# A change to a kernel

A Trainium2 kernel in raw Bass. Each change is traced through the code before it is run; then its result is given, and at the end why.

## The inputs

From the reference program:

~~~python
kernel_name = 'mk_decoder_postln_d2_seqx_r8_6c9b68'
~~~

The reference program's inputs, by name, type and shape:

~~~text
x: float32 [64, 128, 128]
fside_BxSxS_0: float32 [64, 128, 128]
ctx_1024: float32 [64, 120, 128]
L0_attn_wq: float32 [128, 1024]
L0_attn_wk: float32 [128, 1024]
L0_attn_wv: float32 [128, 1024]
L0_attn_wo: float32 [1024, 128]
L0_attn_q_norm_w: float32 [1024]
L0_attn_k_norm_w: float32 [1024]
L0_xattn_Wq: float32 [128, 128]
L0_xattn_bq: float32 [128]
L0_xattn_Wk: float32 [128, 128]
L0_xattn_bk: float32 [128]
L0_xattn_Wv: float32 [128, 128]
L0_xattn_bv: float32 [128]
L0_xattn_Wp: float32 [128, 128]
L0_xattn_bp: float32 [128]
L0_ffn_gate_w: float32 [128, 8]
L0_ffn_ew1: float32 [8, 128, 256]
L0_ffn_ew2: float32 [8, 128, 256]
L0_ffn_ew3: float32 [8, 256, 128]
L0_ffn_sw1: float32 [128, 256]
L0_ffn_sw2: float32 [128, 256]
L0_ffn_sw3: float32 [256, 128]
L1_attn_w_qkv: float32 [128, 384]
L1_attn_w_out: float32 [128, 128]
L1_xattn_Wq: float32 [128, 512]
L1_xattn_Wk: float32 [128, 512]
L1_xattn_Wv: float32 [128, 512]
L1_xattn_Wo: float32 [512, 128]
L1_xattn_bo: float32 [128]
L1_ffn_w_gate: float32 [512, 128]
L1_ffn_w_up: float32 [512, 128]
L1_ffn_w_down: float32 [128, 512]
~~~

## The kernel

This version passes the check below. Parts that the changes do not touch are left out, as marked.

~~~python
from contextlib import ExitStack
import numpy as np
import concourse.bass as bass
from concourse import mybir
F32 = mybir.dt.float32
BF16 = mybir.dt.bfloat16
U32 = mybir.dt.uint32
ALU = mybir.AluOpType
ACT = mybir.ActivationFunctionType
AX = mybir.AxisListType
P = 128
CTX = 120
WH = 8
NH = 16
HD = P // NH
EXPERTS = 8
# ... lines 17 to 26 left out
        self.slot, self.ring, self.count = r % ring, ring, count
# ... lines 28 to 37 left out
    def done(self, per=1, part=None):
        return self.p * (self.ring * per) + (self.slot * per + (per if part is None else part))
    def landed(self):
        return self.p * 16 + 16
def need(eng, sem, value):
    if not isinstance(value, int) or value > 0:
        eng.wait_ge(sem, value)
def looped(at):
    return not isinstance(at.p, int)
def keep_awake(pe, bank, weights, moving, times):
    for _ in range(times):
        pe.matmul(bank, weights, moving, start=True, stop=True)
# ... lines 50 to 57 left out
class Core:
# ... lines 59 to 62 left out
    def sb(self, name, shape, dtype=F32, ctx=None):
        count = int(np.prod(shape[1:]))
        if ctx is None or count >= 64 or dtype == U32:
            return (ctx or self.ctx).enter_context(self.nc.sbuf_tensor(name, shape, dtype))
        part = self.small[:, self.taken:self.taken + count]
        self.taken += count
        return part if len(shape) == 2 else part.rearrange("p (a b) -> p a b", a=shape[1])
# ... lines 70 to 75 left out
    def passed(self, last=False):
# ... lines 77 to 84 left out
def allocate(K):
    K.SS = K.ctx.enter_context(K.nc.psum_tensor("psS", [P, 2048], F32))
    K.S = [K.SS[:, 0:1024], K.SS[:, 1024:2048]]
    K.T = K.ctx.enter_context(K.nc.psum_tensor("psT", [P, 1024], F32))
    K.W = [K.T[:, 0:512], K.T[:, 512:1024]] + [K.ctx.enter_context(K.nc.psum_tensor(f"psW{i}", [P, 512], F32))[:] for i in (2, 3)]
    K.pr = [K.sb(f"pr{i}", [P, 1024]) for i in range(4)]
# ... lines 91 to 97 stand in the diff
    K.emptied = K.ctx.enter_context(K.nc.semaphore("emptied"))
    K.zeros = K.sb("zeros", [P, 2, P])
    K.blank = K.sb("blank", [P, BLANKS, ROW])
    K.half = K.sb("half", [P, 2])
    K.eps = K.sb("eps", [P, 1])
    K.Mself = K.sb("Mself", [P, WH * P])
    K.Nself = K.sb("Nself", [P, WH * P])
    K.Gram = K.sb("Gram", [P, 2 * P])
    K.wide = K.sb("wide", [P, 3, 4 * P])
    K.wideo = K.sb("wideo", [P, 4, P])
    K.xw = K.sb("xw", [P, 4, P])
    K.xb = K.sb("xb", [P, 2])
    K.rowb = K.sb("rowb", [P, 3, P])
    K.rw = K.sb("rw", [P, 6, P])
    K.gate = K.sb("gate", [P, EXPERTS])
    K.e1 = K.sb("e1", [P, EXPERTS + 1, HID])
    K.e2 = K.sb("e2", [P, EXPERTS + 1, HID])
    K.e3 = K.sb("e3", [P, EXPERTS + 1, 2, P])
    K.tg = K.sb("tg", [P, INNER], BF16)
    K.tu = K.sb("tu", [P, INNER], BF16)
    K.td = K.sb("td", [P, 4, P], BF16)
    K.tmean = K.sb("tmean", [P, 3])
    K.tstep = K.sb("tstep", [P, 3])
def set_up(K, D):
    nc = K.nc
    with ExitStack() as ctx:
# ... lines 124 to 127 left out
        qk = K.sb("qk", [P, WH], F32, ctx)
# ... lines 129 to 132 left out
        banks = [K.S[0][:, 0:512], K.S[0][:, 512:1024], K.S[1][:, 0:512], K.S[1][:, 512:1024]] + K.W
        cols = lambda j: slice(j * P, (j + 1) * P)
        with nc.Block() as block:
            @block.sync
            def _(sp):
                sp.dma_start(wT[:, 0, :], D["t_wq"]).then_inc(w_in[0], 16)
                sp.dma_start(wT[:, 1, :], D["t_wk"]).then_inc(w_in[1], 16)
                for n, name in enumerate(("L0_attn_q_norm_w", "L0_attn_k_norm_w")):
                    sp.dma_start(qkw[:, n, :], D[name].rearrange("(h e) -> e h", e=P),
                                 allow_slow_non_contiguous=True).then_inc(norms_in, 16)
                sp.dma_start(K.ident[:], D["c_ident"]).then_inc(norms_in, 16)
# ... lines 144 to 160 left out
            def _(dve):
                dve.wait_ge(norms_in, 48)
                dve.tensor_copy(K.identb[:], K.ident[:])
                dve.tensor_tensor(qk[:], qkw[:, 0, :], qkw[:, 1, :], ALU.mult).then_inc(made, 1)
                dve.wait_ge(w_in[0], 16)
                dve.wait_ge(made, 1)
                for h in range(WH):
                    dve.tensor_scalar(wTs[:, cols(h)], wT[:, 0, cols(h)], qk[:, h:h + 1], None, ALU.mult).then_inc(made, 1)
# ... lines 169 to 217 left out
def attend_window(K, D, tag, x_dram, out_dram, nseq):
    nc = K.nc
    ring = 4
    GROUPS, KEYS, PLACE = 4, 48, 64
# ... lines 222 to 229 left out
    K.taken = 0
    with ExitStack() as ctx:
        def sb(name, shape, dtype=F32):
            return K.sb(tag + name, shape, dtype, ctx)
# ... lines 234 to 245 left out
        pr = K.pr
        nmax = [sb(f"nmax{i}", [P, WH]) for i in range(2)]
        tot = [sb(f"tot{i}", [P, WH]) for i in range(ring)]
        inv = [sb(f"inv{i}", [P, WH]) for i in range(ring)]
        pT = [sb(f"pT{i}", [P, 4 * P]) for i in range(2)]
# ... lines 251 to 263 left out
        S_ps, Y_ps, pT_ps, out_ps = sem("S_ps"), sem("Y_ps"), sem("pT_ps"), sem("out_ps")
        xM_sb, Y_sb, exped = sem("xM_sb"), sem("Y_sb"), sem("exped")
        sT_sb, pT_sb, squared, scaled = sem("sT_sb"), sem("pT_sb"), sem("squared"), sem("scaled")
        biased, maxed, inverted, summed = sem("biased"), sem("maxed"), sem("inverted"), sem("summed")
# ... lines 268 to 275 left out
        heads = lambda t: t[:, 0:WH * PLACE].rearrange("p (h k) -> p h k", k=PLACE)[:, :, 0:KEYS]
        group = lambda g: slice(32 * g, 32 * g + 32)
        with nc.Block() as block:
            @block.sync
            def _(sp):
                def step(c):
# ... lines 282 to 293 left out
                    if c.live and not looped(c):
                        for dst, src in late[3 * c.n:3 * c.n + 3] if c.n < 12 else ():
                            sp.dma_start(dst, src, allow_slow_non_contiguous=True).then_inc(late_in, 16)
# ... lines 297 to 299 left out
                    if l.live:
# ... lines 301 to 303 left out
                        own = x_dram[l.n].rearrange("(g k) d -> k g d", k=32)
                        for at in (0, PLACE):
                            sp.dma_start(near[l.slot][at + BEFORE:at + KEYS, :, :], own).then_inc(near_in[l.slot], 16)
                            sp.dma_start(near[l.slot][at:at + BEFORE, 1:GROUPS, :],
                                         own[32 - BEFORE:32, 0:GROUPS - 1, :]).then_inc(near_in[l.slot], 16)
                pipeline(sp, step, ring, nseq, *span)
                for dst, src in late[36:]:
                    sp.dma_start(dst, src, allow_slow_non_contiguous=True).then_inc(late_in, 16)
# ... lines 312 to 317 left out
            def _(pe):
                pe.wait_ge(cleared, CLEARED)
                def step(c):
# ... lines 321 to 344 left out
                    if b.live:
# ... lines 346 to 348 left out
                        for h in range(WH):
                            for i in range(GROUPS):
# ... lines 351 to 354 left out
                                if h == WH - 1:
                                    last.then_inc(S_ps, 1)
# ... lines 357 to 366 left out
                    if g.live:
                        need(pe, scaled, g.done())
                        pe.transpose(inputs[:, P:2 * P], xs[g.slot % 2][:], K.ident[:]).then_inc(sT_ps, 1)
                    if t.live:
# ... lines 371 to 373 left out
                        for i in range(GROUPS):
                            for k in range(2):
                                rows = slice(PLACE * k, PLACE * k + KEYS)
# ... lines 377 to 385 left out
            def _(act):
# ... lines 387 to 396 left out
                def exps(e, some):
                    if e.live:
# ... lines 399 to 404 left out
                        if some[-1] == WH - 1:
                            last.then_inc(exped, 1)
# ... lines 407 to 417 left out
            def _(dve):
                for i in range(ring):
                    dve.memset(sT[i][:, 0:BEFORE], 0.0).then_inc(cleared, 1)
                    dve.memset(pr[i][:, 0:WH * PLACE].rearrange("p (h k) -> p h k", k=PLACE)[:, :, KEYS:], 0.0).then_inc(cleared, 1)
                    for at in (0, PLACE):
                        dve.memset(near[i][at:at + BEFORE, 0, :], 0.0).then_inc(cleared, 1)
                def step(c):
# ... lines 425 to 427 left out
                    if t.live:
                        need(dve, Y_ps, (t - 2).done(2))
                        need(dve, pT_ps, t.done())
                        dve.tensor_copy(pT[t.slot % 2][:], turns[:]).then_inc(pT_sb, 1)
# ... lines 432 to 463 left out
                    if b.live:
                        need(dve, biased, b.done())
                        need(dve, exped, (b - 2).done())
                        dve.tensor_reduce(nmax[b.slot % 2][:], heads(pr[b.slot]), AX.X, ALU.max, negate=True).then_inc(maxed, 1)
# ... lines 468 to 508 left out
def attend_pairs(K, D, tag, x_dram, out_dram, nseq):
    nc = K.nc
    ring = 4
    J, DH = 4, 64
# ... lines 513 to 519 left out
    K.taken = 0
    with ExitStack() as ctx:
        def sb(name, shape, dtype=F32):
            return K.sb(tag + name, shape, dtype, ctx)
# ... lines 524 to 531 left out
        pr = K.pr
        nmax = [sb(f"nmax{i}", [P, WH]) for i in range(2)]
        tot = [sb(f"tot{i}", [P, WH]) for i in range(ring)]
        inv = [sb(f"inv{i}", [P, WH]) for i in range(ring)]
        pT = [sb(f"pT{i}", [P, WH * P]) for i in range(2)]
# ... lines 537 to 563 left out
        in_ps, proj_ps, S_ps, pT_ps, O_ps, V_ps, out_ps = (sem(n) for n in (
# ... lines 565 to 569 left out
        exped, tanhed, maxed, inverted, weighed = (sem(n) for n in (
# ... lines 571 to 579 left out
        cols = lambda j: slice(j * P, (j + 1) * P)
        rows = lambda half: slice(DH * half, DH * half + DH)
        def place(j, half):
            return (4 * half + j) * P
        with nc.Block() as block:
# ... lines 585 to 604 left out
            def _(pe):
                keep_awake(pe, W3, K.ident[:], K.wide[:, 0, :], 2)
                def step(c):
# ... lines 608 to 637 left out
                    if b.live:
                        need(pe, qk_sb, b.done(2))
                        need(pe, exped, (b - 1).done(2))
                        for j in range(J):
                            for half in range(2):
# ... lines 643 to 645 left out
                                if j == J - 1:
                                    last.then_inc(S_ps, 1)
# ... lines 648 to 672 left out
                    if a.live:
                        need(pe, x_in[a.slot], a.landed())
                        pe.transpose(W2[:, 0:P], x[a.slot][:], K.ident[:]).then_inc(in_ps, 1)
                    if n.live:
                        need(pe, xround, n.done(XR))
                        pe.transpose(W2[:, turned_x], xr[n.slot % 2][:], K.ident[:]).then_inc(xqT_ps, 1)
# ... lines 679 to 696 left out
            def _(act):
                def exps(b, places):
# ... lines 699 to 704 left out
                    for i in places:
                        last = act.activation(pr[b.slot][:, i * P:i * P + CTX], S0[:, i * P:i * P + CTX], ACT.Exp,
                                              bias=nmax[b.slot % 2][:, i:i + 1], accum_out=tot[b.slot][:, i:i + 1])
                        if i % 4 == 3:
                            last.then_inc(exped, 1)
                def step(c):
                    a, m, b, t, n, f, r = c + 3, c + 1, c, c - 3, c - 4, c - 5, c - 6
                    if t.live:
                        need(act, pT_ps, t.done(2))
                        need(act, O_ps, (t - 2).done(2))
                        act.copy(pT[t.slot % 2][0:CTX, inner:], W1[0:CTX, :]).then_inc(pT_sb[1], 1)
# ... lines 716 to 745 left out
            def _(dve):
                def step(c):
# ... lines 748 to 792 left out
                    if t.live:
                        need(dve, O_ps, (t - 2).done(2))
                        need(dve, pT_ps, t.done(2, 1))
                        dve.tensor_copy(pT[t.slot % 2][0:CTX, 0:inner], W0[0:CTX, :]).then_inc(pT_sb[0], 1)
# ... lines 797 to 800 left out
                    if n.live:
# ... lines 802 to 806 left out
                        dve.tensor_reduce(g[:, 0:1], xo[n.slot][:], AX.X, ALU.max, apply_absolute_value=True).then_inc(xround, 1)
# ... lines 808 to 815 left out
                    if b.live:
                        need(dve, S_ps, b.done(2))
                        need(dve, exped, (b - 2).done(2))
                        dve.tensor_reduce(nmax[b.slot % 2][:], S0[:].rearrange("p (h k) -> p h k", h=WH)[:, :, 0:CTX],
                                          AX.X, ALU.max, negate=True).then_inc(maxed, 1)
# ... lines 821 to 834 left out
                    if f.live:
                        need(dve, zround, f.done(ZR, 3))
                        dve.tensor_reduce(s[:, 1:2], z[:], AX.X, ALU.max, apply_absolute_value=True).then_inc(zround, 1)
                pipeline(dve, step, ring, nseq, *span)
            @block.gpsimd
            def _(pool):
                K.clear(pool)
                def weigh(w, half):
                    for i in range(4 * half, 4 * half + 4):
                        last = pool.tensor_scalar(pr[w.slot][:, i * P:i * P + CTX], pr[w.slot][:, i * P:i * P + CTX],
# ... lines 845 to 880 left out
def attend_narrow(K, D, tag, x_dram, out_dram, nseq):
    nc = K.nc
    units, G, J = 2, 4, 4
    part_rows = K.results[0:3 * nseq * P, :].rearrange("(i p a) d -> i p a d", p=P, a=3)
    ring, uring, ucount = 4, 4 * units, nseq * units
    behind = 2
    K.taken = 0
    def heads(j):
        return [(2 * j + i, m) for i in range(2) for m in range(J)]
    def item(u):
        return At(u.p, u.slot // units, ring, nseq)
    def bank(x):
        return looped(x) or 0 <= x.n < nseq + 2 + behind
    with ExitStack() as ctx:
        def sb(name, shape, dtype=F32):
            return K.sb(tag + name, shape, dtype, ctx)
# ... lines 897 to 908 left out
        qk = [sb(f"qk{i}", [P, 2 * P]) for i in range(ring)]
        spun = [sb(f"spun{i}", [P, 2, 2 * P]) for i in range(2)]
        Qm = [sb(f"Qm{i}", [P, J * P]) for i in range(2)]
        Vx = [sb(f"Vx{i}", [P, NH * 32 + 32]) for i in range(ring)]
        pr = K.pr
        nmax = [sb(f"nmax{i}", [P, 8]) for i in range(4)]
# ... lines 915 to 919 left out
        pT = [sb(f"pT{i}", [P, 1024]) for i in range(2)]
# ... lines 921 to 933 left out
        shared_ps, proj_ps, S_ps, pT_ps, O_ps, inv_ps = (sem(n) for n in (
            "shared_ps", "proj_ps", "S_ps", "pT_ps", "O_ps", "inv_ps"))
        shared_sb, invT_sb, oT_sb = (sem(n) for n in ("shared_sb", "invT_sb", "oT_sb"))
        pT_sb = [sem("pT_sb0"), sem("pT_sb1")]
        exped, halves, spun_sb, maxed, inverted, spread = (sem(n) for n in (
            "exped", "halves", "spun_sb", "maxed", "inverted", "spread"))
        summed, counted, meaned, normed = (sem(n) for n in ("summed", "counted", "meaned", "normed"))
        cleared, masked, eased, lnroot = sem("cleared"), sem("masked"), sem("eased"), sem("lnroot")
        W = K.W
        span = (-4 * units, 2 * ring * units, (nseq - 3) // ring * ring * units, (nseq + behind + 2) * units)
        wq, wk, wv, wout = (K.rw[:, n, :] for n in (0, 1, 2, 5))
        rows = lambda g: slice(32 * g, 32 * g + 32)
        with nc.Block() as block:
# ... lines 947 to 967 left out
            def _(pe):
                keep_awake(pe, W[3][:], K.ident[:], K.wide[:, 0, :], 8)
                pe.wait_ge(cleared, ring)
                def turn_sums(r):
                    if r.live and r.slot % units == units - 1:
                        k = item(r)
                        need(pe, spread, k.done())
                        pe.transpose(W[3][:, P:2 * P], invx[k.slot % 2][:], K.ident[:]).then_inc(inv_ps, 1)
                def turn_half(t, half):
                    if t.live:
                        need(pe, exped, t.done(2, half + 1))
                        need(pe, pT_sb[half], (t - 1).done())
                        for n in range(4):
                            last = pe.transpose(W[half][:, n * P:(n + 1) * P],
                                                pr[t.slot % 4][:, (4 * half + n) * P:(4 * half + n + 1) * P], K.ident[:])
                        last.then_inc(pT_ps, 1)
                def step(u):
                    t, j, i = u - 2, u.slot % units, item(u)
                    b, a = i + 1, i + 2
                    turn_half(t, 0)
                    if j == 0 and b.live:
                        need(pe, shared_sb, b.done())
                        for n, w in enumerate((wq, wk, K.rw[:, 3, :], K.rw[:, 4, :])):
                            last = pe.matmul(W[2][:, n * P:(n + 1) * P], w, xT[b.slot][:], start=True, stop=True)
                        last.then_inc(proj_ps, 1)
                    if j == units - 1 and bank(a):
# ... lines 994 to 1003 left out
                            last = pe.matmul(W[2][:, P:2 * P], xT[b.slot][:], wv, start=True, stop=True)
                        if a.live:
                            need(pe, pnormed, a.done())
                            last = pe.transpose(W[2][:, 2 * P:3 * P], x[a.slot][:], K.ident[:])
# ... lines 1008 to 1017 stand in the diff
                        for m in range(J):
                            for half in range(2):
                                g = 2 * j + half
                                last = pe.matmul(K.S[u.slot % 2][:, 512 * half + m * P:512 * half + (m + 1) * P],
                                                 Qm[i.slot % 2][rows(g), m * P:(m + 1) * P], qk[i.slot][rows(g), P:2 * P],
                                                 start=False, stop=(m == J - 1))
                                if m == J - 1:
                                    last.then_inc(S_ps, 1)
                    if t.live:
                        k, tj = item(t), t.slot % units
                        need(pe, pT_sb[0], t.done())
                        need(pe, pT_sb[1], t.done())
                        need(pe, oT_sb, (k - 1).done())
                        for n, (g, m) in enumerate(heads(tj)):
                            h = J * g + m
                            last = pe.matmul(W[3][rows(m), 0:P], Vx[k.slot][:, 32 * h:32 * h + 32],
                                             pT[t.slot % 2][:, n * P:(n + 1) * P], start=(g == 0), stop=(g == G - 1))
                            if n >= 4:
                                last.then_inc(O_ps, 1)
                pipeline(pe, step, uring, ucount, *span)
                keep_awake(pe, K.S[0][:, 0:512], K.ident[:], K.wide[:, 0, :], 5)
            @block.scalar
            def _(act):
                def step(u):
                    e, t = u - 1, u - 2
                    if e.live:
                        need(act, maxed, e.done())
# ... lines 1045 to 1047 left out
                    for n, (g, m) in enumerate(heads((u.slot - 1) % units)):
                        if t.live and n == 4:
                            need(act, O_ps, (t - 2).done(J))
                            need(act, pT_ps, t.done(2))
                            act.copy(pT[t.slot % 2][:, 512:1024], W[1][:]).then_inc(pT_sb[1], 1)
                        if e.live:
                            cols = slice(n * P, (n + 1) * P)
                            at = G * m + g
                            last = act.activation(pr[e.slot % 4][:, cols], K.S[e.slot % 2][:, cols], ACT.Exp,
                                                  bias=nmax[e.slot % 4][:, n:n + 1], accum_out=tot[k.slot][:, at:at + 1])
                            if n % 4 == 3:
                                last.then_inc(exped, 1)
                pipeline(act, step, uring, ucount, *span)
            @block.vector
            def _(dve):
                for i in range(ring):
                    dve.memset(Vx[i][:], 0.0).then_inc(cleared, 1)
                dve.wait_ge(cleared, ring)
                def step(u):
                    t, j, i = u - 2, u.slot % units, item(u)
                    b, a = i + 1, i + 2
                    if t.live:
                        need(dve, O_ps, (t - 2).done(J))
                        need(dve, pT_ps, t.done(2, 1))
                        dve.tensor_copy(pT[t.slot % 2][:, 0:512], W[0][:]).then_inc(pT_sb[0], 1)
                        if j == units - 1:
                            k = item(t)
                            need(dve, exped, t.done(2))
# ... lines 1076 to 1084 left out
                    if r.live and r.slot % units == units - 1:
# ... lines 1086 to 1092 left out
                    if j == units - 1 and bank(a):
# ... lines 1094 to 1101 left out
                        if b.live:
                            need(dve, O_ps, (b - 4).done(units * J))
                            dve.tensor_copy(Vx[b.slot][:].rearrange("p (g r) -> p g r", g=G)[:, :, 0:P].rearrange(
                                "p g (m a) -> p g m a", a=32)[:, :, :, 0:HD],
                                W[2][:, P:2 * P].rearrange("p (g m d) -> p g m d", g=G, m=J))
# ... lines 1107 to 1114 left out
                    q = i + 3
                    if q.live and j == 0:
                        need(dve, pjoined, q.done())
                        dve.bn_stats(pstats[q.slot % 2][:], whole[q.slot % 2][:]).then_inc(pcounted, 1)
                        need(dve, pcounted, q.done())
                        need(dve, peased, (q - 2).done())
                    if u.live:
                        need(dve, S_ps, u.done(2))
                        need(dve, exped, (u - 4).done(2))
                        src = K.S[u.slot % 2][:].rearrange("p (n k) -> p n k", k=P)
                        dve.tensor_reduce(nmax[u.slot % 4][:], src, AX.X, ALU.max, negate=True).then_inc(maxed, 1)
                    if q.live and j == 0:
                        dve.bn_aggr(pmv[q.slot % 2][:], pstats[q.slot % 2][:]).then_inc(pmeaned, 1)
                pipeline(dve, step, uring, ucount, *span)
            @block.gpsimd
            def _(pool):
                K.clear(pool)
                def step(u):
                    j, i = u.slot % units, item(u)
                    b, q, l, k, o = i + 1, i + 3, i + 4, i + (-1), i + (-behind)
                    if j == 0:
                        if b.live:
                            need(pool, halves, b.done(2))
                            need(pool, S_ps, (b - 4).done(2 * units))
                            s = b.slot % 2
                            pool.tensor_tensor(qk[b.slot][:], spun[s][:, 0, :], spun[s][:, 1, :], ALU.add).then_inc(spun_sb, 1)
                            need(pool, spun_sb, b.done())
                            need(pool, S_ps, (b - 2).done(2 * units))
                            pool.tensor_tensor(Qm[s][:].rearrange("p (j q) -> p j q", j=J),
                                               qk[b.slot][:, 0:P].rearrange("p (j q) -> p j q", j=1).to_broadcast([P, J, P]),
                                               K.quadmask[:].rearrange("p (j q) -> p j q", q=1).to_broadcast([P, J, P]),
                                               ALU.mult).then_inc(masked, 1)
                        return
                    s, z = q.slot % 2, o.slot % 2
                    if k.live:
                        need(pool, inverted, k.done())
                        need(pool, inv_ps, (k - 2).done())
                        pool.tensor_tensor(invx[k.slot % 2][:].rearrange("p (h d) -> p h d", h=NH),
                                           inv[k.slot % 2][:].rearrange("p (h a) -> p h a", a=1).to_broadcast([P, NH, HD]),
# ... lines 1154 to 1190 left out
def attend_keys_major(K, D, tag, x_dram, routed, nseq):
    nc = K.nc
    ring = 4
    G, J, R = 4, 4, 4
    gain = HD ** -0.5
    sizes = (CTX, P)
    places = (slice(0, CTX), slice(CTX, CTX + P))
    S = [K.SS[:, 512 * i:512 * i + 512] for i in range(3)]
    T = [K.T[:, 0:512], K.T[:, 512:1024], K.SS[:, 1536:2048]]
    turn = (0, 1, 2, 0, 1, 2, 0, 1)
    before = (6, 7, 5, 0, 1, 2, 3, 4)
    W0, W1 = K.W[2], K.W[3]
    K.taken = 0
    with ExitStack() as ctx:
        def sb(name, shape, dtype=F32):
            return K.sb(tag + name, shape, dtype, ctx)
# ... lines 1207 to 1213 left out
        Qm = [sb(f"Qm{i}", [P, J * P]) for i in range(ring)]
        Vx = [sb(f"Vx{i}", [P, 2, G, P]) for i in range(ring)]
        PT = K.pr
        nmax = [sb(f"nmax{i}", [P, G * J]) for i in range(2)]
# ... lines 1218 to 1241 left out
        in_ps, proj_ps, S_ps, nb_ps, T_ps, ctx_ps, O_ps, Ot_ps, oT_ps, y_ps = (sem(n) for n in (
            "in_ps", "proj_ps", "S_ps", "nb_ps", "T_ps", "ctx_ps", "O_ps", "Ot_ps", "oT_ps", "y_ps"))
        in_sb, qk_sb, v_sb, nb_sb, exped, O_sb, oT_sb = (sem(n) for n in (
            "in_sb", "qk_sb", "v_sb", "nb_sb", "exped", "O_sb", "oT_sb"))
        cleared, ready, masked, put_ctx, split, maxed = (sem(n) for n in (
# ... lines 1247 to 1254 left out
        rows = lambda g: slice(32 * g, 32 * g + 32)
# ... lines 1256 to 1270 left out
        with nc.Block() as block:
# ... lines 1272 to 1301 left out
            def _(pe):
# ... lines 1303 to 1305 left out
                def scores(c, r):
# ... lines 1307 to 1325 left out
                    for n in range(2):
# ... lines 1327 to 1333 left out
                        if c.live:
                            pe.matmul(to[:, 256:256 + CTX + P], Qm[c.slot][rows(g), P * j0 + P:P * j0 + 2 * P],
                                      xf[c.slot][rows(g), every], start=True, stop=True).then_inc(S_ps, 1)
                def weigh(t, ck):
# ... lines 1338 to 1345 left out
                    for j in range(J):
                        for g in range(G):
                            cols = slice(0, P) if j < 3 else slice(P, 2 * P)
# ... lines 1349 to 1353 left out
                def step(c):
# ... lines 1355 to 1372 left out
                    if a.live:
                        need(pe, x_in[a.slot], a.p * 32 + 32)
                        pe.transpose(W0[:, 0:P], x[a.slot][:], K.ident[:]).then_inc(in_ps, 1)
# ... lines 1376 to 1385 left out
                    if n.live:
                        need(pe, scaled, n.done(2))
                        pe.transpose(W0[:, 384:512], O[n.slot % 2][:], K.ident[:]).then_inc(oT_ps, 1)
# ... lines 1389 to 1391 left out
                    if o.live:
                        need(pe, O_sb, o.done())
                        pe.transpose(W1[:, 2 * P:3 * P], OT[o.slot % 2][:, 0:P], K.ident[:])
                        pe.transpose(W1[:, 3 * P:4 * P], OT[o.slot % 2][:, P:2 * P], K.ident[:]).then_inc(Ot_ps, 1)
# ... lines 1396 to 1410 left out
            def _(act):
                act.wait_ge(ready, 2)
                def exps(c, r):
                    t, k, ck, _, _, _ = round_of(c, r)
                    if t.live:
                        need(act, O_ps if ck == 1 else ctx_ps, (t - 1).done(G))
                        for n in range(2):
                            need(act, T_ps, t.done(2 * R, 2 * k + 1 + n))
                            act.activation(PT[k][0:sizes[ck], 512 * n:512 * n + 512], T[turn[2 * r + n]][0:sizes[ck], :],
                                           ACT.Exp).then_inc(exped, 1)
# ... lines 1421 to 1447 left out
            def _(dve):
# ... lines 1449 to 1456 left out
                def maxima(c, r):
                    _, _, _, _, sg, j0 = round_of(c, r)
                    if c.live:
                        need(dve, split, (c - 2).done(5))
                        for n in range(2):
                            need(dve, S_ps, c.done(2 * R, 2 * r + n + 1))
                            src = S[turn[2 * r + n]].rearrange("p (j k) -> p j k", j=2)[:, :, 0:CTX + P]
                            dve.tensor_reduce(nmax[c.slot % 2][:, J * sg[n] + j0:J * sg[n] + j0 + 2], src, AX.X, ALU.max,
                                              negate=True).then_inc(maxed, 1)
                def step(c):
# ... lines 1467 to 1477 left out
                    if n.live:
# ... lines 1479 to 1482 left out
                        dve.tensor_tensor(d[:, :, 3, :], second[:, :, 0:HD],
                                          r[:, :, 3:4].to_broadcast([P, G, HD]), ALU.mult).then_inc(scaled, 1)
# ... lines 1485 to 1589 left out
def experts_sparse(K, D, tag, routed, nseq):
# ... lines 1591 to 1601 left out
    K.taken = 0
    with ExitStack() as ctx:
        def sb(name, shape, dtype=F32):
            return K.sb(tag + name, shape, dtype, ctx)
# ... lines 1606 to 1615 left out
        both = sb("both", grid, BF16)
# ... lines 1617 to 1628 left out
        earlier = sb("earlier", [nseq, nseq, EXPERTS], BF16)
# ... lines 1630 to 1637 left out
        xbT = [sb(f"xbT{i}", [P, P]) for i in range(ring)]
        bth = [sb(f"bth{i}", [P, T]) for i in range(2)]
        bgh = sb("bgh", [P, T])
        bgu = [sb(f"bgu{i}", [P, 2, P]) for i in range(2)]
# ... lines 1642 to 1648 stand in the diff
        gating, exped, sums_ps, rank_ps = (sem(n) for n in ("gating", "exped", "sums_ps", "rank_ps"))
        placed, owned, relabelled = sem("placed"), sem("owned"), sem("relabelled")
        scattered = [sem(f"scattered{i}") for i in range(2)]
        h_ps, hu_ps, out_ps, tanhed, opened, gated, added = (sem(n) for n in (
# ... lines 1653 to 1658 left out
        W = K.W
        G, R = W[0], W[1]
# ... lines 1661 to 1663 left out
        def over_s(v):
            return v.to_broadcast(grid)
        def over_e(v):
            return v.rearrange("p (a e) -> p a e", a=1).to_broadcast(grid)
        with nc.Block() as block:
            @block.sync
            def _(sp):
                sp.dma_start(route[:], D["c_route"]).then_inc(consts_in, 16)
                sp.dma_start(token[:], D["c_token"]).then_inc(consts_in, 16)
                for t, name in enumerate(("t_gate", "t_up", "t_down")):
                    sp.dma_start(tern[t], D[name]).then_inc(late_in, 16)
                sp.dma_start(causal, D["c_causal"]).then_inc(late_in, 16)
# ... lines 1676 to 1690 left out
            def _(pe):
                def place():
                    pe.wait_ge(gating, 14)
                    for e in range(EXPERTS):
                        last = pe.matmul(G[0:nseq, e:e + 1], both[:, :, e], onesb[:, 0:1], start=True, stop=True)
                    last.then_inc(sums_ps, 1)
                    pe.wait_ge(gating, 16)
                    for h in range(2):
                        pe.matmul(G[:, EXPERTS * (1 + h):EXPERTS * (2 + h)], member[0:nseq, h, :], sums, start=True, stop=True)
# ... lines 1700 to 1702 left out
                def shared(u):
                    t = u - 2
                    if u.live:
                        turned = of_pair(routed.xT[:], u).rearrange("p a d -> p (a d)")
                        for w, at0, read, signal in ((K.e1, 0, opened, h_ps), (K.e2, 512, gated, hu_ps)):
                            need(pe, read, (u - 2).done())
                            for blk in range(2):
                                last = pe.matmul(K.S[u.slot % 2][:, at0 + blk * T:at0 + (blk + 1) * T],
# ... lines 1711 to 1724 left out
                keep_awake(pe, W[2], K.ident[:], K.wide[:, 0, :], 6)
# ... lines 1726 to 1732 left out
                def step(b):
# ... lines 1734 to 1737 left out
                    if b.live:
# ... lines 1739 to 1743 left out
                        pe.matmul(K.S[b.slot % 2][:, 0:T], xbT[b.slot % ring][:],
                                  K.e1[:, bass.ds(e, 1), :].rearrange("p a f -> p (a f)"), start=True, stop=True).then_inc(bh_ps, 1)
                        need(pe, bgT_sb, (b - 2).done())
                        pe.matmul(K.S[b.slot % 2][:, 512:512 + T], xbT[b.slot % ring][:],
# ... lines 1748 to 1752 left out
                    if g.live:
                        need(pe, bgated, g.done())
                        for blk in range(2):
                            last = pe.transpose(K.S[g.slot % 2][:, 768 + blk * P:768 + (blk + 1) * P],
                                                bgu[g.slot % 2][:, blk, :], K.ident[:])
# ... lines 1758 to 1765 left out
                                             start=(blk == 0), stop=(blk == 1))
                        last.then_inc(bout_ps, 1)
                    if a.live:
                        need(pe, bT_sb, (a - 2).done())
# ... lines 1770 to 1779 stand in the diff
                act.activation(ex[:], gap[:], ACT.Exp).then_inc(exped, 1)
                def shared(u):
                    need(act, h_ps, u.done())
                    need(act, opened, (u - 2).done())
                    act.activation(th[u.slot % 2][:], K.S[u.slot % 2][:, 0:2 * T], ACT.Tanh, scale=0.5).then_inc(tanhed, 1)
                pipeline(act, shared, ring, pairs, 0, ring, pairs, pairs)
                def step(b):
                    a, g, t = b + 2, b - 1, b - 2
                    if b.live:
                        need(act, bh_ps, b.done())
                        need(act, bopened, (b - 2).done())
                        act.activation(bth[b.slot % 2][:], K.S[b.slot % 2][:, 0:T], ACT.Tanh, scale=0.5).then_inc(btanhed, 1)
                    if g.live:
                        need(act, bgT_ps, g.done())
                        need(act, bout_ps, (g - 2).done())
                        act.copy(bguT[g.slot % 2][:].rearrange("p b t -> p (b t)"), K.S[g.slot % 2][:, 768:1024]).then_inc(bgT_sb, 1)
# ... lines 1796 to 1806 left out
            def _(dve):
# ... lines 1808 to 1811 left out
                dve.tensor_reduce(top[:], logits[:], AX.X, ALU.max).then_inc(gating, 1)
# ... lines 1813 to 1817 left out
                dve.tensor_reduce(at[:], hits[:], AX.X, ALU.max).then_inc(gating, 1)
# ... lines 1819 to 1824 left out
                dve.tensor_reduce(nxt[:], logits[:], AX.X, ALU.max).then_inc(gating, 1)
# ... lines 1826 to 1830 left out
                dve.tensor_reduce(at[:], hits[:], AX.X, ALU.max).then_inc(gating, 1)
# ... lines 1832 to 1839 left out
                dve.tensor_copy(sums, G[0:nseq, 0:EXPERTS])
# ... lines 1841 to 1843 left out
                dve.wait_ge(exped, 1)
# ... lines 1845 to 1854 left out
                dve.tensor_reduce(blocks[:], many[:], AX.X, ALU.add).then_inc(gating, 1)
                dve.wait_ge(gating, 21)
                for h in range(2):
                    dve.tensor_tensor(upto[:, h], blocks[:, h * EXPERTS:(h + 1) * EXPERTS, :].rearrange(
                        "p e a -> p a e").to_broadcast([P, EXPERTS, EXPERTS]), lower, ALU.mult).then_inc(gating, 1)
                dve.wait_ge(gating, 23)
                dve.tensor_reduce(ends[:], upto[:].rearrange("p h e f -> p (h e) f"), AX.X, ALU.add).then_inc(gating, 1)
# ... lines 1862 to 1868 left out
                for h in range(2):
                    dve.tensor_tensor(rank[:, h * hseq:(h + 1) * hseq, :],
                                      R[:, h * hseq * EXPERTS:(h + 1) * hseq * EXPERTS].rearrange("p (s e) -> p s e", e=EXPERTS),
                                      starts[:, h * EXPERTS:(h + 1) * EXPERTS, :].rearrange("p e a -> p a e").to_broadcast(
# ... lines 1873 to 1877 left out
                dve.tensor_reduce(top[:], first[:], AX.X, ALU.add).then_inc(gating, 1)
                dve.tensor_reduce(nxt[:], second[:], AX.X, ALU.add).then_inc(gating, 1)
# ... lines 1880 to 1884 left out
                for h in range(2):
                    dve.tensor_tensor(past[:, h], ends[0:1, h * EXPERTS:(h + 1) * EXPERTS, :].rearrange(
                        "p e a -> p a e").to_broadcast([1, few, EXPERTS]), count[0:1, 0:few].rearrange(
                        "p (b a) -> p b a", a=1).to_broadcast([1, few, EXPERTS]), ALU.is_le).then_inc(gating, 1)
                dve.wait_ge(gating, 35)
                dve.tensor_reduce(owner[0:1], past[:].rearrange("p h b e -> p (h b) e"), AX.X, ALU.add).then_inc(gating, 1)
                dve.wait_ge(gating, 36)
                dve.tensor_copy(expert[:], owner[0:1].rearrange("p b a -> p (b a)")).then_inc(owned, 1)
                def shared(u):
                    t = u - 2
                    if u.live:
                        need(dve, tanhed, u.done())
                        need(dve, gated, (u - 1).done())
                        dve.scalar_tensor_tensor(out=gh[:], in0=th[u.slot % 2][:], scalar=1.0, in1=K.S[u.slot % 2][:, 0:2 * T],
# ... lines 1899 to 1902 left out
                        dve.tensor_tensor(gu[u.slot % 2][:].rearrange("p b t -> p (b t)"), gh[:], K.S[u.slot % 2][:, 2 * T:4 * T],
# ... lines 1904 to 1911 left out
                def step(b):
                    if b.live:
                        need(dve, btanhed, b.done())
                        need(dve, bgated, (b - 1).done())
                        dve.scalar_tensor_tensor(out=bgh[:], in0=bth[b.slot % 2][:], scalar=1.0, in1=K.S[b.slot % 2][:, 0:T],
# ... lines 1917 to 1920 left out
                        dve.tensor_tensor(bgu[b.slot % 2][:].rearrange("p b t -> p (b t)"), bgh[:],
                                          K.S[b.slot % 2][:, 512:512 + T], ALU.mult).then_inc(bgated, 1)
                pipeline(dve, step, deep, nblocks, *bspan)
                dve.wait_ge(late_in, 64)
                dve.memset(ones, 1.0).then_inc(totals, 1)
                for t in range(3):
                    dve.tensor_reduce(tabs[:, t:t + 1], tern[t], AX.X, ALU.add, apply_absolute_value=True).then_inc(totals, 1)
                for t in range(2):
                    w = K.rw[:, t, :].rearrange("p (h a d) -> p h a d", h=NH, a=2)
# ... lines 1930 to 1937 stand in the diff
                dve.reciprocal(tsc[:], K.tmean[:]).then_inc(ternary, 1)
                dve.tensor_scalar(K.tstep[:, 0:1], K.tmean[:, 0:1], 0.5, None, ALU.mult)
                dve.tensor_scalar(K.tstep[:, 2:3], K.tmean[:, 2:3], 1.0 / 127.0, None, ALU.mult)
                dve.wait_ge(ternary, 2)
# ... lines 1942 to 1947 left out
                for t, dst in enumerate((K.tg[:], K.tu[:], K.td[:].rearrange("p b n -> p (b n)"))):
                    dve.tensor_scalar(dst, ternq[t], -1.0, None, ALU.max)
            @block.gpsimd
            def _(pool):
# ... lines 1952 to 1954 left out
                def scatter(h, n):
                    k, s = n // hseq, h * hseq + n % hseq
                    if n == hseq:
                        there = slice(h * hseq, (h + 1) * hseq)
# ... lines 1959 to 1974 left out
def constants(nseq):
    f = np.float32
    q, k = np.arange(P)[:, None], np.arange(P)[None, :]
    rel = k - q
    slopes = np.array([2.0 ** -h for h in range(WH)], f)
    key = q // 32 * 32 - 16 + np.arange(48)[None, :]
    alibi = np.where((key > q) | (key < q - 16) | (key < 0), f(-1e9), slopes[:, None, None] * (key - q).astype(f)).astype(f)
    inv_freq = (1.0 / 10000.0 ** (np.arange(0, HD, 2, dtype=f) / f(HD))).astype(f)
    freqs = (np.arange(P, dtype=f)[:, None] * inv_freq[None, :]).astype(f)
    spin = [np.tile(fn(freqs).astype(f).T, (2 * NH, 1)) for fn in (np.cos, np.sin)]
    gain = f(HD ** -0.5)
    return {
        "c_ident": np.eye(P, dtype=f),
        "c_alibi": np.ascontiguousarray(alibi.transpose(1, 0, 2).reshape(P, WH * 48)),
        "c_route": np.concatenate([
            (q < k).astype(f), np.tile(EXPERTS - np.arange(EXPERTS, dtype=f), (P, 1)),
            np.tile((np.arange(EXPERTS)[None, :] <= np.arange(EXPERTS)[:, None]).astype(f).reshape(1, -1), (P, 1)),
            np.tile(np.arange(2 * P + 8, dtype=f), (P, 1)),
            np.pad(((q < k) & (q // (nseq // 2) == k // (nseq // 2))).astype(f)[:, 0:nseq], ((0, 0), (0, P - nseq))),
            np.repeat((q // (nseq // 2) == np.arange(2)[None, :]).astype(f), P, 1)], 1),
# ... lines 1995 to 2001 stand in the diff
def turned(a):
    lay = np.ascontiguousarray
    return {
        **{f"t_{name}": lay(a[key].transpose(0, 2, 1)) for name, key in (
            ("x", "x"), ("fside", "fside_BxSxS_0"), ("ctx", "ctx_1024"))},
        **{f"t_{name}": lay(a[f"L0_attn_{name}"].reshape(P, WH, P).transpose(2, 1, 0).reshape(P, WH * P))
           for name in ("wq", "wk", "wv")},
        "t_gate": lay(a["L1_ffn_w_gate"].T), "t_up": lay(a["L1_ffn_w_up"].T),
        "t_down": lay(a["L1_ffn_w_down"].reshape(P, 4, P).transpose(2, 1, 0).reshape(P, INNER)),
    }
def build(nc, D, out, nseq):
    with ExitStack() as ctx:
        K = Core(nc, ctx)
        allocate(K)
        K.slots = nc.dram_tensor("slots", [(2 * nseq + 16) * P, ROW], F32, kind="Internal").ap()
        K.results = nc.dram_tensor("results", [(3 * nseq + BLANKS) * P, P], F32, kind="Internal").ap()
# ... lines 2018 to 2020 left out
        with ExitStack() as held:
            R = Routed(K, nseq, held)
# ... lines 2023 to 2026 left out
def kernel(**inputs):
    import concourse.bacc as bacc
    from concourse.bass_utils import run_bass_kernel_spmd
    arrays = {name: np.ascontiguousarray(a) for name, a in inputs.items()}
# ... lines 2031 to 2040 left out
~~~

## The check

Each version is built for the chip and then run in the instruction-level simulator with its race detector on. The run must end, and the outputs must be finite and agree with the reference within bounds. A version can fail by a data race, a semaphore race, a deadlock, NaN or inf, wrong values, a read of memory that it has not written, or a refusal by the build. The simulator fills memory that was never written with NaN and refuses most reads of bytes that still belong to an earlier tile. The race detector takes semaphore waits and drains, with what follows from them, as order. Queue order serves between TensorE's matmuls and transposes, except in the row-tile case below; on another engine it does not order a compute instruction's write after an earlier compute instruction's read, whatever the distance. It also counts as data races, when nothing orders them, two engines on one PSUM bank and 32-partition quadrant, reads included; two matmuls from different row tiles of one tiling mode into one bank and quadrant; and two Pool instructions in which different Q7 cores both read or both write the same 16 partitions, the cores being counted from each operand's start partition. A wait on an engine's compute instruction covers its earlier compute instructions. Most reads of SBUF or PSUM bytes last written under another tensor's name are refused, padding included.

## Change 1, to the kernel above

~~~diff
--- before.py
+++ after.py
@@ -91,7 +91,7 @@
     K.ident = K.sb("ident", [P, P])
     K.identb = K.sb("identb", [P, P], BF16)
     K.alibi = K.sb("alibi", [P, WH * 48])
-    K.causal = K.sb("causal", [P, 4 * P], BF16)
+    K.causal = K.sb("causal", [P, 2, 4 * P], BF16)
     K.quadmask = K.sb("quadmask", [P, 4])
     K.rope = K.sb("rope", [P, 4 * P])
     K.unround = K.sb("unround", [P, 1])
@@ -1008,10 +1008,11 @@
                         last.then_inc(shared_ps, 1)
                     turn_half(t, 1)
                     if u.live:
-                        need(pe, exped, (u - 2).done(2))
-                        for half in range(2):
-                            pe.matmul(K.S[u.slot % 2][:, 512 * half:512 * half + 512], K.identb[:], K.causal[:],
-                                      start=True, stop=False)
+                        for c in range(2):
+                            for half in range(2):
+                                own, queries = (slice(64 * n, 64 * n + 64) for n in (half, c))
+                                pe.matmul(K.S[u.slot % 2][queries, 512 * half:512 * half + 512], K.identb[own, own],
+                                          K.causal[own, c, :], start=True, stop=False)
                     turn_sums(u - 3)
                     if u.live:
                         need(pe, masked, i.done())
@@ -1642,7 +1643,7 @@
         bguT = [sb(f"bguT{i}", [P, 2, P]) for i in range(2)]
         ob = [sb(f"ob{i}", [P, P]) for i in range(ring)]
         tern, ternq = ([K.pr[t][:, half * INNER:(half + 1) * INNER] for t in range(3)] for half in range(2))
-        causal, ones = K.pr[3][:, 0:P], K.pr[3][:, P:2 * P]
+        causal, ones = K.pr[3][:, 0:2 * P], K.pr[3][:, 2 * P:3 * P]
         tabs, tsc = sb("tabs", [P, 3]), sb("tsc", [P, 3])
         late_in, totals, mean_ps, ternary = sem("late_in"), sem("totals"), sem("mean_ps"), sem("ternary")
         consts_in = sem("consts_in")
@@ -1770,10 +1771,10 @@
                         need(pe, xb_in[a.slot], a.landed())
                         pe.transpose(W[a.slot % 2][:, 0:P], xb[a.slot][:, 0:P], K.ident[:]).then_inc(bT_ps, 1)
                 pipeline(pe, step, deep, nblocks, *bspan)
-                keep_awake(pe, K.S[0][:, 0:512], K.ident[:], K.wide[:, 0, :], 12)
                 pe.wait_ge(totals, 4)
                 pe.wait_ge(bT_sb, nblocks)
                 pe.matmul(W[0][:, 0:3], ones, tabs[:], start=True, stop=True).then_inc(mean_ps, 1)
+                keep_awake(pe, K.S[0][:, 0:512], K.ident[:], K.wide[:, 0, :], 12)
             @block.scalar
             def _(act):
                 act.wait_ge(gating, 15)
@@ -1930,8 +1931,9 @@
                     r = K.rw[:, 3 + t, :].rearrange("p (h a d) -> p h a d", h=NH, a=2)
                     dve.tensor_scalar(r[:, :, 0, :], w[:, :, 1, :], -1.0, None, ALU.mult)
                     dve.tensor_copy(r[:, :, 1, :], w[:, :, 0, :])
-                for h in range(4):
-                    dve.tensor_copy(K.causal[:, h * P:(h + 1) * P], causal)
+                for c in range(2):
+                    dve.tensor_copy(K.causal[:, c, :].rearrange("p (h k) -> p h k", h=4),
+                                    causal[:, c * P:(c + 1) * P].rearrange("p (h k) -> p h k", h=1).to_broadcast([P, 4, P]))
                 dve.wait_ge(mean_ps, 1)
                 dve.tensor_scalar(K.tmean[:], W[0][:, 0:3], 1.0 / (INNER * P), 1e-5, ALU.mult, ALU.max).then_inc(ternary, 1)
                 dve.wait_ge(ternary, 1)
@@ -1995,7 +1997,8 @@
         "c_token": (3 * (P * np.arange(nseq)[None, :] + q)).astype(np.uint32),
         "c_spare": np.stack([3 * P * nseq + P * np.arange(BLANKS)[None, :] + q, 0 * q + np.zeros((1, BLANKS))], 2).reshape(
             P, -1).astype(np.uint32),
-        "c_causal": np.where(rel > 0, f(-255 * 2.0 ** 120), f(0)).astype(f),
+        "c_causal": np.tile(np.where(rel > 0, f(-255 * 2.0 ** 120), f(0)).astype(f).reshape(2, 64, P).swapaxes(0, 1).reshape(
+            64, 2 * P), (2, 1)),
         "c_quadmask": (np.arange(P)[:, None] % 32 // HD == np.arange(4)[None, :]).astype(f),
         "c_rope": np.ascontiguousarray(np.concatenate([spin[0] * gain, spin[0], spin[1] * gain, spin[1]], 1)),
     }
~~~

### Trace

1. Hunks in order.
 - `K.causal` grows from [P, 512] to [P, 2, 512] bf16, from 1024 to 2048 bytes a partition.
 - In `attend_narrow` on PE, the wait `need(pe, exped, (u - 2).done(2))` goes. Two 128x128 mask matmuls become four 64x64 ones into `K.S[u.slot % 2]`.
 - In `experts_sparse`, `causal` becomes `K.pr[3][:, 0:256]` and `ones` becomes `K.pr[3][:, 256:384]`.
 - On PE, `keep_awake` into `K.S[0][:, 0:512]` moves behind the mean matmul.
 - On DVE, four copies into `K.causal` become two broadcast copies.
 - `c_causal` becomes a [128, 256] array.

2. Growth of `K.causal`. It adds 1 KiB a partition, and the full total cannot be formed because many allocations are left out. The large ones in `allocate` are `pr` 16 KiB, `Mself` and `Nself` 8 KiB together, `wide` 6 KiB, and e1, e2 and e3 at about 9 KiB each if `HID` is 256. These alone stay far from the roughly 208 KiB usable, which leaves the full total open.

3. Does the removed wait leave the score banks open to overwriting? The banks of `K.S[u.slot % 2]` were last used by unit u-2. Just before the mask stands `turn_half(t, 1)` with t = u-2, which runs `need(pe, exped, t.done(2, half + 1))`. With half = 1 the part is 2, so the value is p*(ring*2) + slot*2 + 2. The removed `(u - 2).done(2)` takes part = per = 2, the same number. For u = 2, t = 0 and both give 2. For u = 9, t = 7 gives slot 7 of a ring of 8, hence 16. For the last u the same identity holds.
 For u = 0 and 1, t is not live and there is no earlier unit in this phase; the old value was 0 or less and `need` skipped it. In the looped part u-2 lies well inside the count. The wait is duplicated, not lost.

4. Does that wait also cover DVE's read of the bank? DVE's `tensor_reduce` of unit u-2 increments `maxed`, and ACT runs `need(act, maxed, e.done())` before the exps that increment `exped`. The exps wait on DVE, and PE waits on the exps. That closes both readers.

5. Mask values. `own` is 64*half to 64*half+63, and `queries` is 64*c to 64*c+63. The generator unpacks over `(half, c)` in the order own, queries. The stationary is `identb[own, own]`, a diagonal block and so a 64x64 identity. Output row 64c+m gets `causal[64*half+m, c, :]`.
 The host array: `reshape(2, 64, P)` gives [c, m, k], `swapaxes(0, 1)` gives [m, c, k], and the reshape puts query 64c+m at row m, columns c*128 to c*128+127. `np.tile(..., (2, 1))` repeats rows 0-63 at 64-127. For half = 1, c = 0, m = 5, partition 69 holds the row of query 5, as needed. For half = 0, c = 1, m = 63, partition 63 holds the row of query 127. The value -255 * 2**120 is finite and has eight significant bits, exact in bf16. Values agree.

6. The DVE copies. Out is `K.causal[:, c, :]` viewed as [P, 4, 128]. In is a [P, 128] slice viewed as [P, 1, 128] and broadcast to [P, 4, 128]. The shapes match and each of the four heads gets the same keys. For c = 0 and 1 all 1024 elements of each partition are written, so no NaN remains. `late_in` reaches 64 from three ternary loads plus the causal load, and `wait_ge(late_in, 64)` precedes.

7. `pr[3]` columns. The DMA writes 0:256 and the memset writes 256:384, disjoint. The ternary tiles are in pr[0] to pr[2]. `ones` is read by PE after `totals` 4, which counts the memset and three reductions. Other uses of `pr[3]` in this phase, if any, are in left-out lines.

8. Written bits. Each 64-partition mask matmul has `start=True`. The Trainium skill's PSUM page says the clear covers the bank times the 32-partition quadrants written. So c = 0 clears and sets quadrants 0 and 1, and c = 1 quadrants 2 and 3. Does c = 1 wipe c = 0's bits? The quadrants differ, so no. All 512 columns of the bank are set in all four quadrants. The scores that follow use `start=False` over 128 partitions and add everywhere.

9. Row tiles. For mask matmuls the row tile is `own`, fixed by half, and the bank is also fixed by half: bank 0 sees only rows 0-63 and bank 1 only rows 64-127. In issue order, (c0, h0), (c0, h1), (c1, h0), (c1, h1) never put both row tiles of the 64x64 mode in one bank. Had `own` followed c, they would still have been in different quadrants; here they are in different banks.
 Scores: g = 2j + half with 32 rows and 128 columns. At j = 0, bank 0 gets g = 0 and bank 1 gets g = 1; at j = 1, the other pair of banks gets g = 2 and g = 3. One row tile per bank in that mode.
 Question: do a mask from rows 64-127 and a score from rows 32-63 in bank 1 of unit j = 0 conflict? Their modes differ (64x64 against 32x128), and the check names different row tiles of one tiling mode. The broader phrase about queue order across row tiles leaves a small doubt, because the old full-array mask shared rows with every score. By the stated bank rule this does not count.

10. Operand legality. Partition starts 0 and 64 with spans of 64 match for both inputs. The output starts at partition 0 or 64, 512 fp32 columns in one bank, with bf16 on both inputs. The Trainium skill's TensorE page takes the row tile from the inputs' start and the column tile from the output's start, which is satisfied.

11. Moved `keep_awake`. It writes bank `K.S[0][:, 0:512]`, now after waits on `totals` and `bT_sb`, hence after DVE's block pipeline too. It is ordered after more than before. DVE meanwhile reads `W[0]`, a different bank. The mean matmul keeps both its waits, and `mean_ps` comes no later, so no cycle arises. The moved matmuls read only `K.ident` and `K.wide`, which no printed tail line writes.

12. Weighing. No fault was met. The riskiest new access is the 64-row mask matmul into a bank that 32-row score matmuls then accumulate on. `own` tied to half and g = 2j + half close it within each mode. The overwrite of S is closed by `turn_half(t, 1)`, whose `exped` value equals the removed one. The forecast is that the version passes.

Verdict before the run: it passes the check (chance of passing: 83 in 100).

### Result

The version passed the check. It also gave the right result on a Trainium2 chip.

## Why change 1 passed

A near version failed with a data race:

~~~text
PsumBankConflict: PSUM bank conflict (core 0): DVE READ(psS) and the earlier PE WRITE(psS) both use PSUM bank 0, partitions 0-31, and nothing orders them: the earlier instruction is PE instruction #10351 and engine DVE is only synchronized with PE instructions through #10336.
Prior Instruction I-13922 :  PE Matmult out=[dt.float32@psS_set+384:[[2048, 128], [1, 128]]] in=[dt.float32@self1_qk0_set+128:[[256, 32], [1, 128]], dt.float32@self1_Qm0_set+384:[[512, 32], [1, 128]]] start_tensor_calc=False stop_tensor_calc=True tile_size=(32, 128) tile_position=(0, 0)  update:S[self1_S_ps]++1
[cut]
~~~

From that version to this one (the hunks that bear on the fault; 4 others are left out):

~~~diff
--- before.py
+++ after.py
@@ -887,7 +887,5 @@
     K.taken = 0
     def heads(j):
-        return [(g, (g + 2 * j + i) % J) for i in range(2) for g in range(G)]
-    def scores_of(j):
-        return K.SS[:].rearrange("p (g u i k) -> p u i g k", g=G, u=units, i=2)[:, j]
+        return [(2 * j + i, m) for i in range(2) for m in range(J)]
     def item(u):
         return At(u.p, u.slot // units, ring, nseq)
@@ -1011,18 +1009,20 @@
                     turn_half(t, 1)
                     if u.live:
-                        need(pe, exped, (u - 2).done(2))
-                        for g in (0, 2, 1, 3):
-                            for c in range(2):
-                                own, queries = (slice(64 * n, 64 * n + 64) for n in (g // 2, c))
-                                pe.matmul(K.SS[queries, 512 * g + 256 * j:512 * g + 256 * j + 256], K.identb[own, own],
-                                          K.causal[own, 256 * c:256 * c + 256], start=True, stop=False)
+                        for c in range(2):
+                            for half in range(2):
+                                own, queries = (slice(64 * n, 64 * n + 64) for n in (half, c))
+                                pe.matmul(K.S[u.slot % 2][queries, 512 * half:512 * half + 512], K.identb[own, own],
+                                          K.causal[own, c, :], start=True, stop=False)
                     turn_sums(u - 3)
                     if u.live:
                         need(pe, masked, i.done())
-                        for n, (g, m) in enumerate(heads(j)):
-                            last = pe.matmul(scores_of(j)[:, n // G, g, :], Qm[i.slot % 2][rows(g), m * P:(m + 1) * P],
-                                             qk[i.slot][rows(g), P:2 * P], start=False, stop=(n >= G))
-                            if n >= G:
-                                last.then_inc(S_ps, 1)
+                        for m in range(J):
+                            for half in range(2):
+                                g = 2 * j + half
+                                last = pe.matmul(K.S[u.slot % 2][:, 512 * half + m * P:512 * half + (m + 1) * P],
+                                                 Qm[i.slot % 2][rows(g), m * P:(m + 1) * P], qk[i.slot][rows(g), P:2 * P],
+                                                 start=False, stop=(m == J - 1))
+                                if m == J - 1:
+                                    last.then_inc(S_ps, 1)
                     if t.live:
                         k, tj = item(t), t.slot % units
@@ -1056,5 +1055,5 @@
                             cols = slice(n * P, (n + 1) * P)
                             at = G * m + g
-                            last = act.activation(pr[e.slot % 4][:, cols], scores_of(e.slot % units)[:, n // G, g, :], ACT.Exp,
+                            last = act.activation(pr[e.slot % 4][:, cols], K.S[e.slot % 2][:, cols], ACT.Exp,
                                                   bias=nmax[e.slot % 4][:, n:n + 1], accum_out=tot[k.slot][:, at:at + 1])
                             if n % 4 == 3:
@@ -1122,7 +1121,8 @@
                         need(dve, peased, (q - 2).done())
                     if u.live:
-                        need(dve, S_ps, u.done(G))
+                        need(dve, S_ps, u.done(2))
                         need(dve, exped, (u - 4).done(2))
-                        dve.tensor_reduce(nmax[u.slot % 4][:].rearrange("p (i g) -> p i g", i=2), scores_of(j), AX.X, ALU.max, negate=True).then_inc(maxed, 1)
+                        src = K.S[u.slot % 2][:].rearrange("p (n k) -> p n k", k=P)
+                        dve.tensor_reduce(nmax[u.slot % 4][:], src, AX.X, ALU.max, negate=True).then_inc(maxed, 1)
                     if q.live and j == 0:
                         dve.bn_aggr(pmv[q.slot % 2][:], pstats[q.slot % 2][:]).then_inc(pmeaned, 1)
~~~

The change could most easily have broken at the overwrite of the score banks, since it deletes `need(pe, exped, (u - 2).done(2))`. `turn_half(t, 1)`, just before, runs `need(pe, exped, t.done(2, half + 1))` with t = u - 2 and half = 1, the same value. That wait suffices because masks and scores go to `K.S[u.slot % 2]`: consecutive units use banks 0-1 and 2-3, so the unit that DVE and ACT may still be reading, u - 1, is elsewhere. `maxed` before `exped` adds DVE's read of u - 2.

The near version used `scores_of(j)`, where bank g holds both units, 256 columns each. Its named write, `psS_set+384` with `Qm0_set+384` in row tile (0, 0), is g = 0, m = 3 of unit j = 1, in bank 0. Of the printed DVE lines of this phase only the `tensor_reduce` reads `psS`, and for unit j = 1 itself `need(dve, S_ps, u.done(G))` would cover this write; so the read is that of the preceding j = 0 unit, which waits only for its own scores; the message says DVE was synchronized only through #10336, and the write is #10351. No wait on u - 2 holds PE off u - 1's banks. The rule, two engines on one bank and 32-partition quadrant even at disjoint columns, comes from the check and the message; the Trainium skill's PSUM page states it for the chip. The near version on a chip: not run.

The trace in hindsight. The forecast was right. Steps 3 and 4 decided it: the deleted wait equals the one inside `turn_half(t, 1)`, and `exped` follows `maxed`, so both readers of the same bank pair are covered. Step 2 assumed 256 for `HID`, which is not printed; step 3 used the ordinary slot arithmetic of a class partly left out; step 7 left other uses of `pr[3]` open. The pass, with the correct chip result, shows that none of these hid a fault, though not what `HID` is, and it settles the doubt in step 9 about a 64-row mask followed by a 32-row score in one bank, for this kernel. Step 9 put each unit on its own pair of banks, but did not single this out as what keeps u - 1's readers apart from u's writes.

To carry over. When a wait before PSUM writes is removed or the score layout changes, find the surviving wait with the same value, then list by bank, not by column, which units' reads it covers and which unit may still be read.
